# Start-up reordering of the decoder layer: input loads, first K sums, first layer norm, dt projection, and the scan lead constant

A Trainium2 kernel in raw Bass, reviewed for correctness before it was run.

## The reference

~~~python
import numpy as np
import jax
import jax.numpy as jnp
def _softmax(x, axis=-1):
    return jax.nn.softmax(x, axis=axis)
def _gelu(x):
    return jax.nn.gelu(x, approximate=True)
def _silu(x):
    return jax.nn.silu(x)
def _sigmoid(x):
    return jax.nn.sigmoid(x)
def _layernorm(x, axis=-1, eps=1e-05):
    m = jnp.mean(x, axis=axis, keepdims=True)
    v = jnp.var(x, axis=axis, keepdims=True)
    return (x - m) / jnp.sqrt(v + eps)
def _scatter_add(tgt, idx, src, axis=0):
    return tgt.at[idx].add(src)
def _segment_sum(src, seg, n):
    return jax.ops.segment_sum(src, seg, n)
kernel_name = 'mk_decoder_preln_d1_seqx_r8_d7a0a1'
def setup_inputs(seed: int=0):
    np.random.seed(seed)
    _w = jnp.asarray
    def _rec_inputs():
        import jax
        import jax.numpy as jnp
        _rk = jax.random.key(seed)
        x = 7.22e-05 + 1 * jax.random.normal(jax.random.fold_in(_rk, 1), (8, 128, 512), jnp.float32)
        _lenS = 128 - jax.random.randint(jax.random.fold_in(_rk, 7), (8,), 0, max(1, 128 // 4) + 1, jnp.int32)
        _lenS2 = 128 - jax.random.randint(jax.random.fold_in(_rk, 8), (8,), 0, max(1, 128 // 4) + 1, jnp.int32)
        _ctx_4096P = jax.random.normal(jax.random.fold_in(_rk, 11), (8, 16, 512), jnp.float32)
        _ctx_4096c = jax.random.dirichlet(jax.random.fold_in(_rk, 511), 0.3 * jnp.ones((16,), jnp.float32), (8, 128))
        _ctx_4096t = jnp.einsum('bsk,bkd->bsd', _ctx_4096c, _ctx_4096P)
        _ctx_4096t = _ctx_4096t * jax.lax.rsqrt(jnp.mean(jnp.square(_ctx_4096t)) + 1e-12) * 0.953939
        ctx_4096 = 4.13588e-05 + 0.999923 * (_ctx_4096t + 0.3 * jax.random.normal(jax.random.fold_in(_rk, 611), (8, 128, 512), jnp.float32))
        _validS = jnp.arange(128)[None, :] < _lenS[:, None]
        _validS2 = jnp.arange(128)[None, :] < _lenS2[:, None]
        _causal = jnp.tril(jnp.ones((128, 128), dtype=bool))
        mask_BxSxS2_bk0 = jnp.logical_not(jnp.broadcast_to(_validS2[:, None, :], (8, 128, 128)))
        return (x, ctx_4096, mask_BxSxS2_bk0)
    x, ctx_4096, mask_BxSxS2_bk0 = _rec_inputs()
    def _L0_attn_setup():
        import jax, jax.numpy as jnp
        import numpy as np
        import math
        D_MODEL = 256
        D_STATE = 16
        EXPAND = 2
        D_INNER = D_MODEL * EXPAND
        DT_RANK = math.ceil(D_MODEL / 16)
        BATCH, SEQ_LEN = (2, 64)
        key = jax.random.key(seed)
        ks = jax.random.split(key, 6)
        x = jax.random.normal(ks[0], (BATCH, SEQ_LEN, D_INNER), dtype=jnp.float32)
        A_log = jnp.log(jax.random.uniform(ks[1], (D_INNER, D_STATE), minval=0.5, maxval=16.0, dtype=jnp.float32))
        D = jnp.ones((D_INNER,), dtype=jnp.float32)
        x_proj_w = 0.02 * jax.random.normal(ks[2], (DT_RANK + 2 * D_STATE, D_INNER), dtype=jnp.float32)
        dt_init_std = DT_RANK ** (-0.5)
        dt_proj_w = jax.random.uniform(ks[3], (D_INNER, DT_RANK), minval=-dt_init_std, maxval=dt_init_std, dtype=jnp.float32)
        dt = jnp.exp(jax.random.uniform(ks[4], (D_INNER,), dtype=jnp.float32) * (math.log(0.1) - math.log(0.001)) + math.log(0.001))
        dt = jnp.clip(dt, 0.0001, None)
        dt_proj_b = dt + jnp.log(-jnp.expm1(-dt))
        return {'x': x, 'A_log': A_log, 'D': D, 'x_proj_w': x_proj_w, 'dt_proj_w': dt_proj_w, 'dt_proj_b': dt_proj_b}
    _L0_attn_all = _L0_attn_setup()
    _L0_attn_in = {k: v for k, v in _L0_attn_all.items() if k in ('A_log', 'D', 'x_proj_w', 'dt_proj_w', 'dt_proj_b')}
    del _L0_attn_all
    def _L0_xattn_setup():
        import jax, jax.numpy as jnp
        import numpy as np
        B, LQ, LK, D, H, DH = (2, 128, 128, 512, 32, 128)
        EPS = 1e-05
        def _rmsnorm(x, weight):
            var = jnp.mean(jnp.square(x), axis=-1, keepdims=True)
            return x * jax.lax.rsqrt(var + EPS) * weight
        key = jax.random.key(seed)
        ks = jax.random.split(key, 8)
        scale = 0.02
        return {'hidden_states': jax.random.normal(ks[0], (B, LQ, D), jnp.float32), 'key_value_states': jax.random.normal(ks[1], (B, LK, D), jnp.float32), 'attention_mask': jax.random.randint(ks[2], (B, LQ, LK), 0, 2) > 0, 'position_bias': jax.random.normal(ks[3], (H, LQ, LK), jnp.float32), 'ln_weight': jnp.ones((D,), jnp.float32), 'w_q': jax.random.normal(ks[4], (H * DH, D), jnp.float32) * scale, 'w_k': jax.random.normal(ks[5], (H * DH, D), jnp.float32) * scale, 'w_v': jax.random.normal(ks[6], (H * DH, D), jnp.float32) * scale, 'w_out': jax.random.normal(ks[7], (D, H * DH), jnp.float32) * scale}
    _L0_xattn_all = _L0_xattn_setup()
    _L0_xattn_in = {k: v for k, v in _L0_xattn_all.items() if k in ('position_bias', 'ln_weight', 'w_q', 'w_k', 'w_v', 'w_out')}
    del _L0_xattn_all
    def _L0_ffn_setup():
        import jax, jax.numpy as jnp
        import numpy as np
        B_SZ, S, D_IN, D_OUT = (4, 512, 512, 512)
        E, R = (16, 16)
        key = jax.random.key(seed)
        ks = jax.random.split(key, 6)
        x = jax.random.normal(ks[0], (B_SZ, S, D_IN), dtype=jnp.float32)
        W = jax.random.normal(ks[1], (D_OUT, D_IN), dtype=jnp.float32) * (1.0 / np.sqrt(D_IN))
        b = jax.random.normal(ks[2], (D_OUT,), dtype=jnp.float32) * 0.01
        A = jax.random.normal(ks[3], (E, R, D_IN), dtype=jnp.float32) * (1.0 / np.sqrt(D_IN))
        Bw = jax.random.normal(ks[4], (E, D_OUT, R), dtype=jnp.float32) * (1.0 / np.sqrt(R))
        probs = jax.random.uniform(ks[5], (E,), dtype=jnp.float32)
        probs = probs / jnp.sum(probs)
        return {'x': x, 'W': W, 'b': b, 'A': A, 'B': Bw, 'probs': probs}
    _L0_ffn_all = _L0_ffn_setup()
    _L0_ffn_in = {k: v for k, v in _L0_ffn_all.items() if k in ('W', 'b', 'A', 'B', 'probs')}
    del _L0_ffn_all
    return {'x': x, 'ctx_4096': ctx_4096, 'mask_BxSxS2_bk0': mask_BxSxS2_bk0, 'L0_attn_A_log': _L0_attn_in['A_log'], 'L0_attn_D': _L0_attn_in['D'], 'L0_attn_x_proj_w': _L0_attn_in['x_proj_w'], 'L0_attn_dt_proj_w': _L0_attn_in['dt_proj_w'], 'L0_attn_dt_proj_b': _L0_attn_in['dt_proj_b'], 'L0_xattn_position_bias': _L0_xattn_in['position_bias'], 'L0_xattn_ln_weight': _L0_xattn_in['ln_weight'], 'L0_xattn_w_q': _L0_xattn_in['w_q'], 'L0_xattn_w_k': _L0_xattn_in['w_k'], 'L0_xattn_w_v': _L0_xattn_in['w_v'], 'L0_xattn_w_out': _L0_xattn_in['w_out'], 'L0_ffn_W': _L0_ffn_in['W'], 'L0_ffn_b': _L0_ffn_in['b'], 'L0_ffn_A': _L0_ffn_in['A'], 'L0_ffn_B': _L0_ffn_in['B'], 'L0_ffn_probs': _L0_ffn_in['probs']}
def reference(x, ctx_4096, mask_BxSxS2_bk0, L0_attn_A_log, L0_attn_D, L0_attn_x_proj_w, L0_attn_dt_proj_w, L0_attn_dt_proj_b, L0_xattn_position_bias, L0_xattn_ln_weight, L0_xattn_w_q, L0_xattn_w_k, L0_xattn_w_v, L0_xattn_w_out, L0_ffn_W, L0_ffn_b, L0_ffn_A, L0_ffn_B, L0_ffn_probs):
    import jax
    import jax.numpy as jnp
    def _L0_attn_ref(x, A_log, D, x_proj_w, dt_proj_w, dt_proj_b):
        import jax, jax.numpy as jnp
        import numpy as np
        import math
        D_MODEL = 256
        D_STATE = 16
        EXPAND = 2
        D_INNER = D_MODEL * EXPAND
        DT_RANK = math.ceil(D_MODEL / 16)
        BATCH, SEQ_LEN = (2, 64)
        A = -jnp.exp(A_log)
        xp = jnp.einsum('bld,rd->blr', x, x_proj_w)
        dt_in = xp[..., :DT_RANK]
        B = xp[..., DT_RANK:DT_RANK + D_STATE]
        C = xp[..., DT_RANK + D_STATE:]
        dt = jax.nn.softplus(jnp.einsum('blr,dr->bld', dt_in, dt_proj_w) + dt_proj_b)
        dA = jnp.exp(dt[..., None] * A)
        dBx = dt[..., None] * B[:, :, None, :] * x[..., None]
        def step(h, inp):
            dA_t, dBx_t, C_t = inp
            h = dA_t * h + dBx_t
            y = jnp.einsum('bdn,bn->bd', h, C_t)
            return (h, y)
        h0 = jnp.zeros((x.shape[0], D_INNER, D_STATE), dtype=x.dtype)
        _, ys = jax.lax.scan(step, h0, (jnp.moveaxis(dA, 1, 0), jnp.moveaxis(dBx, 1, 0), jnp.moveaxis(C, 1, 0)))
        y = jnp.moveaxis(ys, 0, 1) + D * x
        return y
    def _L0_xattn_ref(hidden_states, key_value_states, attention_mask, position_bias, ln_weight, w_q, w_k, w_v, w_out):
        import jax, jax.numpy as jnp
        import numpy as np
        B, LQ, LK, D, H, DH = (2, 128, 128, 512, 32, 128)
        EPS = 1e-05
        def _rmsnorm(x, weight):
            var = jnp.mean(jnp.square(x), axis=-1, keepdims=True)
            return x * jax.lax.rsqrt(var + EPS) * weight
        x = _rmsnorm(hidden_states, ln_weight)
        b, lq, _ = x.shape
        lk = key_value_states.shape[1]
        h_q = (x @ w_q.T).reshape(b, lq, H, DH)
        h_k = (key_value_states @ w_k.T).reshape(b, lk, H, DH)
        h_v = (key_value_states @ w_v.T).reshape(b, lk, H, DH)
        score = jnp.einsum('bqhd,bkhd->bhqk', h_q, h_k)
        score = score + position_bias[None]
        m = attention_mask[:, None]
        score = jnp.where(m, score, -jnp.inf)
        score = jax.nn.softmax(score, axis=-1)
        score = jnp.where(m, score, 0.0)
        attn = jnp.einsum('bhqk,bkhd->bqhd', score, h_v).reshape(b, lq, H * DH)
        out = attn @ w_out.T
        return hidden_states + out
    def _L0_ffn_ref(x, W, b, A, B, probs):
        import jax, jax.numpy as jnp
        import numpy as np
        B_SZ, S, D_IN, D_OUT = (4, 512, 512, 512)
        E, R = (16, 16)
        out = jnp.einsum('bsd,od->bso', x, W) + b
        h = jnp.einsum('bsd,erd->bser', x, A)
        contrib = jnp.einsum('bser,e,eor->bso', h, probs, B)
        return out + contrib
    x = x + _L0_attn_ref(_layernorm(x, axis=-1), L0_attn_A_log, L0_attn_D, L0_attn_x_proj_w, L0_attn_dt_proj_w, L0_attn_dt_proj_b)
    x = x + _L0_xattn_ref(_layernorm(x, axis=-1), ctx_4096, mask_BxSxS2_bk0, L0_xattn_position_bias, L0_xattn_ln_weight, L0_xattn_w_q, L0_xattn_w_k, L0_xattn_w_v, L0_xattn_w_out)
    x = x + _L0_ffn_ref(_layernorm(x, axis=-1), L0_ffn_W, L0_ffn_b, L0_ffn_A, L0_ffn_B, L0_ffn_probs)
    return x
_drawn_inputs = setup_inputs
def setup_inputs(seed=0):
    import zlib
    import numpy as np
    out = dict(_drawn_inputs(seed))
    spreads = {'L0_attn_D': (1.0, 0.2), 'L0_xattn_ln_weight': (1.0, 0.6)}
    factors = {'L0_attn_A_log': 5.424,
     'L0_attn_x_proj_w': 2.738,
     'L0_attn_dt_proj_w': 8.0,
     'L0_attn_dt_proj_b': 3.828,
     'L0_ffn_b': 29.916,
     'L0_ffn_probs': 3.138}
    for name, (base, spread) in spreads.items():
        noise = np.random.default_rng([zlib.crc32(name.encode()), seed]).standard_normal(out[name].shape)
        drawn = base * np.exp(spread * noise) if base else spread * noise
        out[name] = jnp.asarray(drawn.astype(out[name].dtype))
    for name, factor in factors.items():
        out[name] = (out[name] * factor).astype(out[name].dtype)
    return out
~~~

## The kernel before

This version passed the check below.

Parts that the change does not touch are left out, as marked.

~~~python
from contextlib import ExitStack
import concourse.bass as bass
from concourse import mybir
F32 = mybir.dt.float32
F32R = mybir.dt.float32r
BF16 = mybir.dt.bfloat16
U8 = mybir.dt.uint8
ALU = mybir.AluOpType
ACT = mybir.ActivationFunctionType
AX_X = mybir.AxisListType.X
P = 128
B = 8
S = 128
D = 512
C = D // P
T = B * S
H = 32
N = 16
R = 16
RX = R + 2 * N
G = 4
NG = H // G
HB = B // 2
HT = HB * S
KP = 2 * G
STEPS = 2 * H
TRI = 3
NSTEP = N * C
E = 16
ER = E * 16 // P
WARM = 24
KY = 6
KZ = 10
SUMS = 2 * G + B
SPAN = 16
LEAD = 4
PER = 10
EPS = 1e-5
MASKED = -1e30
def decoder_layer(nc, a):
    k_dram = nc.dram_tensor("k_scratch", (STEPS, P, HT), F32, kind="Internal").ap()
    v_dram = nc.dram_tensor("v_scratch", (STEPS, P, HT), F32, kind="Internal").ap()
    xp_dram = nc.dram_tensor("xp_scratch", (2, N, T), F32, kind="Internal").ap()
    v_dram_g = v_dram.rearrange("(q h) p x -> q p h x", h=G)
    with ExitStack() as whole:
        def sb(stack, name, shape, dt=F32, side="left"):
            return stack.enter_context(nc.sbuf_tensor(name, shape, dt, side=side))
        acc = whole.enter_context(nc.psum_tensor("acc", [P, 4, 512], F32))
        misc = whole.enter_context(nc.psum_tensor("misc", [P, 4, 512], F32))
        psQ, psS, psT, psO = (misc[:, i, :] for i in range(4))
        b_ps = [bank.rearrange("p a t -> p (a t)") for bank in (acc[:, 2:4, :], misc[:, 0:2, :])]
        h_ps = misc[:, 2:4, :].rearrange("p a t -> p (a t)")
        base = sb(whole, "base", [P, B, D])
        ident = sb(whole, "ident", [P, P])
        maskadd = sb(whole, "maskadd", [P, B, S], BF16)
        anykey = sb(whole, "anykey", [P, B])
        lnw = sb(whole, "lnw", [P, C])
        stats = sb(whole, "stats", [P, B, 6])
        mv = sb(whole, "mv", [P, B, 2])
        var = sb(whole, "var", [P, 2 * B])
        rstd = sb(whole, "rstd", [P, 2 * B])
        tmp8 = sb(whole, "tmp8", [P, 2 * B])
        with ExitStack() as low:
            ctx_hi = sb(low, "ctx_hi", [P, C, T], F32R, "right")
            ctx_lo = sb(low, "ctx_lo", [P, C, T], F32R, "right")
            wraw = sb(low, "wraw", [P, C, G * P], F32, "right")
            wk_hi = sb(low, "wk_hi", [P, C, G * P], F32R, "right")
            wk_lo = sb(low, "wk_lo", [P, C, G * P], F32R, "right")
            wv_hi = sb(low, "wv_hi", [P, C, G * P], F32R, "right")
            wv_lo = sb(low, "wv_lo", [P, C, G * P], F32R, "right")
            kst = [sb(low, f"kst{i}", [P, HT], F32, "right") for i in range(2)]
# ... lines 72 to 109 left out
        pt_sb = [sb(whole, f"pt_sb{i}", [P, HB, S]) for i in pair]
        bias = [sb(whole, f"bias{i}", [P, S]) for i in pair]
        bm = [sb(whole, f"bm{i}", [P, HB, S]) for i in pair]
        negm = [sb(whole, f"negm{i}", [P, HB]) for i in pair]
# ... lines 114 to 120 left out
        def sem(name):
            return whole.enter_context(nc.semaphore(name))
# ... lines 123 to 133 left out
        ffn_in, out_stored = sem("ffn_in"), sem("out_stored")
        ident_set, ident_done, mask_done = sem("ident_set"), sem("ident_done"), sem("mask_done")
        ctx_hi_done, ctx_lo_done = sem("ctx_hi_done"), sem("ctx_lo_done")
        wk_hi_0, wk_lo_0 = sem("wk_hi_0"), sem("wk_lo_0")
        w_hi_done, w_lo_done = sem("w_hi_done"), sem("w_lo_done")
        k_done, k_evac, v_done, v_evac = sem("k_done"), sem("k_evac"), sem("v_done"), sem("v_evac")
        ln_var, ln_log, ln_exp = sem("ln_var"), sem("ln_log"), sem("ln_exp")
# ... lines 141 to 154 left out
        mx_done, exp_done, rec_done, recv_done = sem("mx_done"), sem("exp_done"), sem("rec_done"), sem("recv_done")
        p_ready, t_done, pt_evac, pv_done = sem("p_ready"), sem("t_done"), sem("pt_evac"), sem("pv_done")
        ot_hi_done, ot_lo_done, o_done, x2_done = sem("ot_hi_done"), sem("ot_lo_done"), sem("o_done"), sem("x2_done")
        eb_done, weff_ps, weff_sum = sem("eb_done"), sem("weff_ps"), sem("weff_sum")
        weff_hi_done, weff_lo_done = sem("weff_hi_done"), sem("weff_lo_done")
        ln3_done, bias_added, zf_ps = sem("ln3_done"), sem("bias_added"), sem("zf_ps")
        zf_hi_done, zf_lo_done, f_done, out_ready = sem("zf_hi_done"), sem("zf_lo_done"), sem("f_done"), sem("out_ready")
        dve_chain = sem("dve_chain")
        block = whole.enter_context(nc.Block())
        def pipeline(eng, step, behind=lambda g: None):
            for g in range(4):
                step(g, g, 0)
                behind(g)
            with eng.Fori(2, H // 2 - 1) as i:
                for p in pair:
                    step(2 * i + p, p, 0)
            for g in range(H - 2, H + 4):
                step(g, g, g // H)
            with eng.Fori(H // 2 + 2, H - 1) as i:
                for p in pair:
                    step(2 * i + p, p, 1)
            for g in range(STEPS - 2, STEPS + 3):
                step(g, g, 1)
        def known(g):
            return isinstance(g, int)
        def runs(g):
            return not known(g) or 0 <= g < STEPS
        def in_count(g, p, n):
            return n * (g // 2 + 1) if known(g) else n // 2 * (g - p) + n
        @block.sync
        def _(sp):
            for c in range(C):
                sp.dma_start(wraw[:, c], a["wk"][0][:, c]).then_inc(ctx_in[c], 16)
                sp.dma_start(ctx_raw[:, c], a["ctxT"][:, c]).then_inc(ctx_in[c], 16)
            for i in range(2):
                sp.dma_start(w_tok[:, HB * i:HB * (i + 1)],
                             a["x"][HB * i:HB * (i + 1)].rearrange("b t d -> t b d")).then_inc(x_in[i], 16)
            for dst, src in ((negA, "A_log"), (dskip, "D"), (dtb, "dt_b"), (xpw, "xp_w"), (dtw, "dt_w"), (lnw, "ln_w")):
                sp.dma_start(dst[:], a[src]).then_inc(params_in, 16)
            sp.dma_start(maskraw[:], a["mask"].rearrange("b q k -> q b k")).then_inc(params_in, 16)
            def k_store(g, j):
                sp.wait_ge(k_evac, KP * g + j + 1)
                sp.dma_start(k_dram[H * (j % 2) + G * g + j // 2], kst[j % 2][:]).then_inc(k_stored[j % 2], 16)
            def v_store(g, q):
                sp.wait_ge(v_evac, B * g + 2 * q + 2)
                sp.dma_start(v_dram_g[NG * (q // 2) + g, :, :, 2 * P * (q % 2):2 * P * (q % 2 + 1)],
                             vst[q % 2][:, :, :, :].rearrange("p h b d -> p h (b d)")).then_inc(v_stored[q % 2], 16)
            def load_w(w_of_group, c):
                sp.dma_start(wraw[:, c], w_of_group[:, c]).then_inc(wraw_in, 16)
            def k_group(g, more, start=3):
                for j in range(KP):
                    k_store(g, j)
                    if more and start <= j < start + C:
                        if j == start:
                            sp.wait_ge(w_lo_done, 2 * g + 1)
                        load_w(a["wk"][g + 1], j - start)
            def v_group(g, more):
                for q in range(4):
                    v_store(g, q)
                    if more and 1 <= q < 3:
                        if q == 1:
                            sp.wait_ge(w_lo_done, 2 * g + 2)
                        for c in range(2 * (q - 1), 2 * q):
                            load_w(a["wv"][g + 1], c)
            for c in range(C):
                sp.wait_ge(wk_lo_0, c + 1)
                load_w(a["wv"][0], c)
            k_group(0, True, KP - C)
            v_group(0, True)
            sp.wait_ge(dt_ps, C)
            sp.wait_ge(xp_stored, 16)
            sp.dma_start(base[:], a["x"].rearrange("b t d -> t b d")).then_inc(x_again, 16)
            with sp.Fori(1, NG - 1) as g:
                k_group(g, True)
                v_group(g, True)
            def load_wq(h, p):
                sp.dma_start(wq_raw[p][:], a["wq"][h]).then_inc(wq_in[p], 16)
            def load_kb(g, h, p):
                sp.dma_start(k_sb[p][:], k_dram[g]).then_inc(kb_in[p], 16)
                sp.dma_start(bias[p][:], a["pbias"][h]).then_inc(kb_in[p], 16)
            for j in range(KY):
                k_store(NG - 1, j)
            sp.wait_ge(y_ready, NSTEP)
            for g in range(2):
                load_wq(g, g)
            for j in range(KY, KP):
                k_store(NG - 1, j)
            v_store(NG - 1, 0)
            for i in range(2):
                sp.wait_ge(k_stored[i], 16 * KP // 2 * NG)
            sp.wait_ge(v_stored[1], 16 * 2 * (NG - 1))
            sp.wait_ge(v_stored[0], 16 * 2 * (NG - 1) + 16)
# ... lines 247 to 288 left out
        @block.tensor
        def _(pe):
            def three(out, w_hi, w_lo, m_hi, m_lo, first, last):
                pe.matmul(out, w_hi, m_hi, start=first, stop=False)
                pe.matmul(out, w_hi, m_lo, start=False, stop=False)
                return pe.matmul(out, w_lo, m_hi, start=False, stop=last)
            def k_part(j, bank, c):
                hd, half = slice(j // 2 * P, (j // 2 + 1) * P), slice(j % 2 * HT, (j % 2 + 1) * HT)
                return three(acc[:, bank], wk_hi[:, c, hd], wk_lo[:, c, hd], ctx_hi[:, c, half], ctx_lo[:, c, half],
                             c == 0, c == C - 1)
            def k_sum(g, j):
                if j < 2:
                    pe.wait_ge(v_evac, B * g + j - 1)
                else:
                    pe.wait_ge(k_evac, KP * g + j - 1)
                for c in range(C):
                    mm = k_part(j, j % 2, c)
                mm.then_inc(k_done, 1)
            def v_sum(g, b):
                if b < 2:
                    pe.wait_ge(k_evac, KP * g + KP - 1 + b)
                else:
                    pe.wait_ge(v_evac, B * g + b - 1)
                tok = slice(b * S, (b + 1) * S)
                for c in range(C):
                    mm = three(acc[:, b % 2], ctx_hi[:, c, tok], ctx_lo[:, c, tok], wv_hi[:, c], wv_lo[:, c],
                               c == 0, c == C - 1)
                mm.then_inc(v_done, 1)
            pe.wait_ge(ident_done, 1)
            for i in range(WARM):
                pe.transpose(misc[:, i % 4, 0:P], ident[:], ident[:])
            for c in range(C):
                pe.wait_ge(ctx_hi_done, c + 1)
                for j in range(4):
                    w_part, m_part = slice(j // 2 * P, (j // 2 + 1) * P), slice(j % 2 * HT, (j % 2 + 1) * HT)
                    pe.matmul(acc[:, j], wk_hi[:, c, w_part], ctx_hi[:, c, m_part], start=(c == 0), stop=False)
                pe.wait_ge(ctx_lo_done, c + 1)
                pe.wait_ge(wk_lo_0, c + 1)
                for j in range(4):
                    w_part, m_part = slice(j // 2 * P, (j // 2 + 1) * P), slice(j % 2 * HT, (j % 2 + 1) * HT)
                    pe.matmul(acc[:, j], wk_hi[:, c, w_part], ctx_lo[:, c, m_part], start=False, stop=False)
                    mm = pe.matmul(acc[:, j], wk_lo[:, c, w_part], ctx_hi[:, c, m_part], start=False, stop=(c == C - 1))
                    if c == C - 1:
                        mm.then_inc(k_done, 1)
            def k_sum_0(j):
                pe.wait_ge(k_evac, j - 3 if j < 6 else j - 1)
                for c in range(C):
                    mm = k_part(j, j % 2, c)
                mm.then_inc(k_done, 1)
            def dt_proj(c):
                if c >= 2:
                    pe.wait_ge(sp_abs, c - 1)
                for half in range(2):
                    mm = pe.matmul(misc[:, 2 * (c % 2) + half], dtw[:, c * P:(c + 1) * P],
                                   xp_sb[0:R, half * HT:(half + 1) * HT], start=True, stop=True)
                mm.then_inc(dt_ps, 1)
            def x_chunk(c):
                if c >= 2:
                    pe.wait_ge(xt_evac, c)
                for b in range(B):
                    if c == 0:
                        pe.wait_ge(ln1_done, b + 1)
                    mm = pe.transpose(misc[:, 2 * min(c, 1) + b // HB, b % HB * S:(b % HB + 1) * S],
                                      w_tok[:, b, c * P:(c + 1) * P], ident[:])
                mm.then_inc(xt_ps, 1)
            def x_proj(c):
                pe.wait_ge(xt_evac, c + 1)
                for half in range(2):
                    mm = pe.matmul(misc[0:RX, half], xpw[:, c], y[:, c, half * HT:(half + 1) * HT],
                                   start=(c == 0), stop=(c == C - 1))
                if c == C - 1:
                    mm.then_inc(xp_ps, 1)
            k_sum_0(4)
            k_sum_0(5)
            x_chunk(0)
            x_chunk(1)
            k_sum_0(6)
            x_chunk(2)
            pe.wait_ge(params_in, 16 * 7)
            x_proj(0)
            x_proj(1)
            x_chunk(3)
            x_proj(2)
            x_proj(3)
            k_sum_0(7)
            pe.wait_ge(w_lo_done, 1)
            v_sum(0, 0)
            pe.wait_ge(xp_evac, 1)
            for c in range(2):
                dt_proj(c)
            v_sum(0, 1)
            for c in range(2, C):
                dt_proj(c)
            for b in range(2, B):
                v_sum(0, b)
            def k_group(g, js):
                pe.wait_ge(w_lo_done, 2 * g)
                for j in js:
                    k_sum(g, j)
            def v_group(g, bs=range(B)):
                pe.wait_ge(w_lo_done, 2 * g + 1)
                for b in bs:
                    v_sum(g, b)
            with pe.Fori(1, NG - 1) as g:
                k_group(g, range(KP))
                v_group(g)
            def last_sums(js):
                for j in js:
                    if j in (0, KP):
                        pe.wait_ge(w_lo_done, 2 * (NG - 1) + j // KP)
                    if j < KP:
                        k_sum(NG - 1, j)
                    else:
                        v_sum(NG - 1, j - KP)
            last_sums(range(KY))
            pe.wait_ge(y_ready, NSTEP)
            for b in range(B):
                if b >= 4:
                    pe.wait_ge(x1_done, b - 3)
                for c in range(C):
                    mm = pe.transpose(misc[:, b % 4, c * P:(c + 1) * P], y[:, c, b * S:(b + 1) * S], ident[:])
                mm.then_inc(yt_ps, 1)
            last_sums(range(KY, KZ))
            for c in range(C):
                if c >= 2:
                    pe.wait_ge(z_lo_done, c - 1)
                for b in range(B):
                    if c == 0:
                        pe.wait_ge(zn_done, b + 1)
                    mm = pe.transpose(misc[:, 2 * (c % 2) + b // HB, b % HB * S:(b % HB + 1) * S],
                                      w_tok[:, b, c * P:(c + 1) * P], ident[:])
                mm.then_inc(zt_ps, 1)
                last_sums([KZ + c])
# ... lines 422 to 431 left out
            def f_input(half, *free):
                bank = acc if half else misc
                for c in range(C):
                    pe.wait_ge(*free[c])
                    for b in range(HB):
                        if c == 0:
                            pe.wait_ge(ln3_done, half * HB + b + 1)
                        mm = pe.transpose(bank[:, c, b * S:(b + 1) * S], xn[:, half * HB + b, c * P:(c + 1) * P], ident[:])
                    mm.then_inc(zf_ps, 1)
            def step(g, par, half):
# ... lines 442 to 446 left out
                if runs(g):
                    tok = slice(half * HT, (half + 1) * HT)
                    pe.wait_ge(wq_lo_done, g + 1)
                    if not known(g) or g:
# ... lines 451 to 455 left out
                if runs(g - 2):
# ... lines 457 to 459 left out
                    for b in range(HB):
                        mm = pe.transpose(psT[:, b * S:(b + 1) * S], prob[p][:, b], ident[:])
                    mm.then_inc(t_done, 1)
                if runs(g - 1):
# ... lines 464 to 467 left out
                    for b in range(HB):
                        mm = pe.matmul(psS[:, b * S:(b + 1) * S], q_sb[1 - p][:, b * S:(b + 1) * S],
                                       k_sb[1 - p][:, b * S:(b + 1) * S], start=True, stop=True)
                    mm.then_inc(s_done, 1)
                if known(g) and STEPS <= g <= STEPS + 1:
                    weff_sum_of(2 * (g - STEPS) + 1)
                if runs(g - 3):
                    h = (g - 3) % H if known(g) else 1
                    q = 1 - p
                    if known(g) and g == 3:
                        pe.wait_ge(k_evac, KP * NG)
                        pe.wait_ge(v_evac, B * NG)
                    pe.wait_ge(ot_lo_done, g - 2)
                    pe.wait_ge(wo_lo_done, g - 2)
                    for b in range(HB):
                        tok = slice(b * S, (b + 1) * S)
                        if known(g) and g - 3 == H:
                            pe.wait_ge(x2_done, b + 1)
# ... lines 486 to 488 left out
                if runs(g - 2):
# ... lines 490 to 493 left out
                    for b in range(HB):
                        mm = pe.matmul(psO[:, b * S:(b + 1) * S], v_sb[p][:, b], pt_sb[p][:, b], start=True, stop=True)
                    mm.then_inc(pv_done, 1)
            def behind(g):
# ... lines 498 to 500 left out
            for half in range(2):
                if half:
                    f_input(1, *((x2_done, HB + c + 1) for c in range(C)))
                for b in range(half * HB, (half + 1) * HB):
                    if half:
                        pe.wait_ge(out_ready, b - HB + 1)
                    tok = slice(b * S, (b + 1) * S)
                    for c in range(C):
                        if b == half * HB:
# ... lines 510 to 516 left out
        def _(act):
            def inverse_root(n, part):
                act.wait_ge(ln_var, n)
                act.activation(tmp8[:, part], var[:, part], ACT.Ln).then_inc(ln_log, 1)
                act.wait_ge(ln_log, n)
                act.activation(rstd[:, part], tmp8[:, part], ACT.Exp, scale=-0.5).then_inc(ln_exp, 1)
            def split_w(m, hi):
                act.wait_ge(wraw_in, 16 * C * m)
                act.activation(hi[:], wraw[:], ACT.Copy).then_inc(w_hi_done, 1)
            def k_copy(g, j, first=False):
                act.wait_ge(k_done, KP * g + j + 1)
                if not first or j >= 2:
                    act.wait_ge(k_stored[j % 2], 16 * (KP // 2 * g + j // 2))
                bank = j if first and j < 4 else j % 2
                act.activation(kst[j % 2][:], acc[:, bank], ACT.Copy).then_inc(k_evac, 1)
            def v_copy(g, b, first=False):
                act.wait_ge(v_done, B * g + b + 1)
                q = b // 2
                if not first or q >= 2:
                    act.wait_ge(v_stored[q % 2], 16 * (2 * g + q // 2))
                act.activation(vst[q % 2][:, :, b % 2], acc[:, b % 2].rearrange("p (h d) -> p h d", d=P),
                               ACT.Copy).then_inc(v_evac, 1)
            def dA_exp(n, c):
                act.wait_ge(da_free, C * n + c + 1)
                act.activation(dA[c % 2][:, :, 1:S], dt_[:, c].rearrange("p (b s) -> p b s", s=S)[:, :, 1:S],
                               ACT.Exp, scale=negA[:, c, n:n + 1]).then_inc(da_ready, 1)
            def load_bc(n):
                if n >= TRI:
                    act.wait_ge(prod_done, C * (n - TRI + 1))
                    act.wait_ge(b_ready, n - TRI + 1)
                elif n == 2:
                    act.wait_ge(sp_done, C)
                act.dma_start(bc[n % TRI][:], xp_dram[:, n].partition_broadcast(P)).then_inc(bc_in[n % TRI], 16)
            def b_copy(n):
                act.wait_ge(bc_in[n % TRI], 16 * (n // TRI + 1))
                if n >= 2:
                    act.wait_ge(dbx_done, C * (n - 1))
                act.activation(b_ps[n % 2], bc[n % TRI][:, 0], ACT.Copy).then_inc(b_ready, 1)
            def exps(done, upto):
                for j in range(done, upto):
                    n, c = j // C, j % C
                    dA_exp(n, c)
                    if c == 2 and n + 2 < N:
                        load_bc(n + 2)
                    if c == 3 and n + 1 < N:
                        b_copy(n + 1)
                return max(done, upto)
            def due(s):
                return min(NSTEP, max(0, LEAD + PER * s // SPAN))
            for c in range(C):
                act.wait_ge(ctx_in[c], 32)
                act.activation(wk_hi[:, c], wraw[:, c], ACT.Copy).then_inc(wk_hi_0, 1)
                act.activation(ctx_hi[:, c], ctx_raw[:, c], ACT.Copy).then_inc(ctx_hi_done, 1)
            act.wait_ge(ident_done, 1)
            act.activation(anykey[:, 0:1], ident[:, 0:1], ACT.Ln, bias=1.0)
            for j in range(2):
                k_copy(0, j, True)
            inverse_root(1, slice(0, B))
            for j in range(2, 5):
                k_copy(0, j, True)
            split_w(1, wv_hi)
            k_copy(0, 5, True)
            def x_copy(c):
                act.wait_ge(xt_ps, c + 1)
                act.activation(y[:, c].rearrange("p (h t) -> p h t", t=HT), misc[:, 2 * min(c, 1):2 * min(c, 1) + 2],
                               ACT.Copy).then_inc(xt_evac, 1)
            x_copy(0)
            x_copy(1)
            k_copy(0, 6, True)
            x_copy(2)
            x_copy(3)
            act.wait_ge(params_in, 16 * 7)
            act.activation(negA[:], negA[:], ACT.Exp).then_inc(a_exp, 1)
            act.wait_ge(a_exp, 1)
            act.activation(negA[:], negA[:], ACT.Copy, scale=-1.0).then_inc(a_neg, 1)
            act.wait_ge(xp_ps, 1)
            act.activation(xp_sb[0:RX, :].rearrange("p (h t) -> p h t", t=HT), misc[0:RX, 0:2], ACT.Copy).then_inc(xp_evac, 1)
            act.wait_ge(xp_evac, 1)
            act.dma_start(xp_dram.rearrange("a n t -> (a n) t"), xp_sb[R:RX, :]).then_inc(xp_stored, 16)
            k_copy(0, 7, True)
            split_w(2, wk_hi)
            v_copy(0, 0, True)
            def softplus_exp(c):
                act.wait_ge(sp_max, c + 1)
                act.activation(w[:, c].rearrange("p (h t) -> p h t", t=HT), misc[:, 2 * (c % 2):2 * (c % 2) + 2], ACT.Abs,
                               bias=dtb[:, c:c + 1]).then_inc(sp_abs, 1)
                act.wait_ge(sp_abs, c + 1)
                act.activation(w[:, c], w[:, c], ACT.Exp, scale=-1.0).then_inc(sp_exp, 1)
            def softplus_log(c):
                act.wait_ge(sp_exp, c + 1)
                act.activation(u[:, c], w[:, c], ACT.Ln, bias=1.0).then_inc(sp_log, 1)
            for n in range(2):
                act.wait_ge(xp_stored, 16)
                load_bc(n)
            softplus_exp(0)
            softplus_exp(1)
            v_copy(0, 1, True)
            softplus_exp(2)
            softplus_exp(3)
            softplus_log(0)
            v_copy(0, 2, True)
            softplus_log(1)
            softplus_log(2)
            softplus_log(3)
            v_copy(0, 3, True)
            b_copy(0)
            act.wait_ge(a_neg, 1)
            emitted = exps(0, 2)
            for c in range(C):
                act.wait_ge(u_done, c + 1)
                act.activation(y[:, c], y[:, c], ACT.Copy, scale=dskip[:, c:c + 1]).then_inc(y0_done, 1)
            for b in range(4, B):
                emitted = exps(emitted, due(b - B))
                v_copy(0, b, True)
            for g in range(1, NG):
                for i in range(SUMS if g < NG - 1 else KZ - 2):
                    if i == 1:
                        act.wait_ge(v_done, B * g)
                        split_w(2 * g + 1, wv_hi)
                    if i == KP and g < NG - 1:
                        act.wait_ge(k_done, KP * g + KP)
                        split_w(2 * g + 2, wk_hi)
                    emitted = exps(emitted, due(SPAN * (g - 1) + i))
                    if i < KP:
                        k_copy(g, i)
                    else:
                        v_copy(g, i - KP)
            def last_copies(js):
                for j in js:
                    if j < KP:
                        k_copy(NG - 1, j)
                    else:
                        v_copy(NG - 1, j - KP)
            inverse_root(2, slice(0, 2 * B))
            last_copies(range(KZ - 2, KZ))
            def split_wq(g, p):
                act.wait_ge(wq_in[p], in_count(g, p, 16))
                if not known(g) or g > 1:
                    act.wait_ge(q_done, g - 1)
                act.activation(wq_hi[p][:], wq_raw[p][:], ACT.Copy).then_inc(wq_hi_done, 1)
            def split_wo(g, p):
                act.wait_ge(wo_in[p], in_count(g, p, 16))
                if not known(g) or g > 1:
# ... lines 660 to 669 left out
            def step(g, par, half):
# ... lines 671 to 682 left out
                if runs(g - 1):
                    q = 1 - p
                    act.wait_ge(mx_done, g)
                    for b in range(HB):
                        last = act.activation(prob[q][:, b], prob[q][:, b], ACT.Exp, bias=negm[q][:, b:b + 1],
                                              accum_out=psum[q][:, b:b + 1])
                    last.then_inc(exp_done, 1)
# ... lines 690 to 694 left out
                if known(g) and g == STEPS - 2:
                    inverse_root(3, slice(0, HB))
                if known(g) and g == STEPS:
                    high_weff(range(2))
# ... lines 699 to 705 left out
            pipeline(act, step, behind)
            high_weff(range(3, C))
            for half in range(2):
                bank = acc if half else misc
                for c in range(C):
                    act.wait_ge(zf_ps, C * half + c + 1)
                    act.activation(zf_hi[:, c, half * HT:(half + 1) * HT], bank[:, c], ACT.Copy).then_inc(zf_hi_done, 1)
                if half == 0:
                    inverse_root(4, slice(HB, B))
        @block.vector
        def _(dve):
            links = [0]
            def link(ins):
                links[0] += 1
                ins.then_inc(dve_chain, 1)
                dve.wait_ge(dve_chain, links[0])
            def moments(tile, bs):
                for b in bs:
                    last = dve.bn_stats(stats[:, b], tile[:, b])
                link(last)
                for b in bs:
                    last = dve.bn_aggr(mv[:, b], stats[:, b])
                link(last)
            def refine(n, part):
                dve.wait_ge(ln_exp, n)
                link(dve.tensor_tensor(tmp8[:, part], rstd[:, part], rstd[:, part], ALU.mult))
                link(dve.tensor_tensor(tmp8[:, part], tmp8[:, part], var[:, part], ALU.mult))
                link(dve.tensor_scalar(tmp8[:, part], tmp8[:, part], -0.5, 1.5, ALU.mult, ALU.add))
                link(dve.tensor_tensor(rstd[:, part], rstd[:, part], tmp8[:, part], ALU.mult))
            def norm(out, tile, b):
                return dve.tensor_scalar(out, tile, mv[:, b, 0:1], rstd[:, b:b + 1], ALU.subtract, ALU.mult)
            for c in range(C):
                dve.wait_ge(ctx_hi_done, c + 1)
                dve.tensor_tensor(ctx_lo[:, c], ctx_raw[:, c], ctx_hi[:, c].bitcast(F32), ALU.subtract).then_inc(ctx_lo_done, 1)
            everyone = slice(0, B)
            for i in range(2):
                dve.wait_ge(x_in[i], 16)
                moments(w_tok, range(HB * i, HB * (i + 1)))
            dve.tensor_scalar(var[:, 0:B], mv[:, :, 1], EPS, None, ALU.add).then_inc(ln_var, 1)
            refine(1, everyone)
            for b in range(B):
                norm(w_tok[:, b], w_tok[:, b], b).then_inc(ln1_done, 1)
            dve.wait_ge(params_in, 16 * 7)
            dve.tensor_scalar(maskadd[:], maskraw[:], 1.0, -MASKED, ALU.subtract, ALU.mult).then_inc(mask_done, 1)
            dve.tensor_reduce(anykey[:], maskraw[:], AX_X, ALU.max).then_inc(mask_done, 1)
            def softplus_max(c):
                dve.wait_ge(dt_ps, c + 1)
                dve.tensor_scalar(dt_[:, c].rearrange("p (h t) -> p h t", t=HT), misc[:, 2 * (c % 2):2 * (c % 2) + 2],
                                  dtb[:, c:c + 1], 0.0, ALU.add, ALU.max).then_inc(sp_max, 1)
            def rest_of_one(c):
                e, v = w[:, c], v_tile[c]
                dve.wait_ge(sp_exp, c + 1)
                link(dve.tensor_scalar(v, e, 1.0, -1.0, ALU.add, ALU.add))
                dve.tensor_tensor(v, e, v, ALU.subtract).then_inc(sp_rest, 1)
            def softplus_sum(c):
                v = v_tile[c]
                dve.wait_ge(sp_rest, c + 1)
                dve.wait_ge(sp_log, c + 1)
                link(dve.tensor_tensor(v, v, u[:, c], ALU.add))
                dve.tensor_tensor(dt_[:, c], dt_[:, c], v, ALU.add).then_inc(sp_done, 1)
            v_tile = [dA[c][:, :, :].rearrange("p b s -> p (b s)") for c in range(2)] + [bc[2][:, c] for c in range(2)]
            softplus_max(0)
            softplus_max(1)
            rest_of_one(0)
            softplus_max(2)
            rest_of_one(1)
            softplus_max(3)
            rest_of_one(2)
            rest_of_one(3)
            for c in range(C):
                softplus_sum(c)
                if c < 2:
                    dve.wait_ge(sp_done, c + 1)
                    dve.memset(dA[c][:, :, 0:1], 0.0).then_inc(da_free, 1)
# ... lines 780 to 823 left out
            dve.tensor_scalar(var[:, B:2 * B], mv[:, :, 1], 1.0 + EPS, EPS * EPS, ALU.mult, ALU.add).then_inc(ln_var, 1)
            refine(2, slice(0, 2 * B))
            for b in range(B):
                dve.tensor_scalar(w_tok[:, b], base[:, b], mv[:, b, 0:1], rstd[:, B + b:B + b + 1], ALU.subtract,
# ... lines 828 to 839 left out
            def step(g, par, half):
                p = par % 2
                if runs(g - 2):
# ... lines 843 to 845 left out
                    dve.wait_ge(rec_done, g - 1)
                    dve.tensor_tensor(rec[p][:], rec[p][:], anykey[:, sh * HB:(sh + 1) * HB], ALU.mult).then_inc(recv_done, 1)
                    dve.wait_ge(recv_done, g - 1)
                    dve.tensor_tensor(prob[p][:], prob[p][:], rec[p][:, :].unsqueeze(2).to_broadcast([P, HB, S]),
# ... lines 850 to 856 left out
                if runs(g - 1):
# ... lines 858 to 863 left out
                    dve.wait_ge(sb_done, g)
                    dve.tensor_reduce(negm[q][:], prob[q][:], AX_X, ALU.max, negate=True).then_inc(mx_done, 1)
                if known(g):
                    if g - 3 == H - 1:
# ... lines 868 to 892 left out
            def moments_3(half):
                part = slice(half * HB, (half + 1) * HB)
                dve.wait_ge(x2_done, (half + 1) * HB)
                moments(base, range(half * HB, (half + 1) * HB))
                dve.tensor_scalar(var[:, part], mv[:, part, 1], EPS, None, ALU.add).then_inc(ln_var, 1)
            def norm_3(bs):
                if bs[0] % HB == 0:
                    refine(3 + bs[0] // HB, slice(bs[0], bs[0] + HB))
                for b in bs:
                    norm(xn[:, b], base[:, b], b).then_inc(ln3_done, 1)
# ... lines 903 to 923 left out
        def _(pool):
            pool.memset(ident[:], 0.0).then_inc(ident_set, 1)
            pool.wait_ge(ident_set, 1)
            pool.affine_select(out=ident[:], in_=ident[:], compare_op=ALU.not_equal, fill=1.0, base=0,
                               pattern=[[-1, P]], channel_multiplier=1).then_inc(ident_done, 1)
            for c in range(C):
                pool.wait_ge(wk_hi_0, c + 1)
                pool.tensor_tensor(wk_lo[:, c], wraw[:, c], wk_hi[:, c].bitcast(F32), ALU.subtract).then_inc(wk_lo_0, 1)
            def low_w(m, hi, lo):
                pool.wait_ge(w_hi_done, m)
                pool.tensor_tensor(lo[:], wraw[:], hi[:].bitcast(F32), ALU.subtract).then_inc(w_lo_done, 1)
            def add_y(j):
                c = j % C
# ... lines 937 to 939 left out
                pool.tensor_tensor(y[:, c], y[:, c], w[:, c], ALU.add).then_inc(y_ready, 1)
            low_w(1, wv_hi, wv_lo)
            low_w(2, wk_hi, wk_lo)
            added = 0
            for m in range(3, 2 * NG):
                for j in range(added, LEAD + PER * (m - 3) // 2):
                    add_y(j)
                added = LEAD + PER * (m - 3) // 2
                low_w(m, wv_hi if m % 2 else wk_hi, wv_lo if m % 2 else wk_lo)
            for j in range(added, NSTEP):
                add_y(j)
# ... lines 951 to 954 left out
            def step(g, par, half):
# ... lines 956 to 958 left out
                if runs(g):
# ... lines 960 to 963 left out
                    if not known(g) or g >= 2:
                        pool.wait_ge(sb_done, g - 1)
                    pool.tensor_tensor(bm[p][:], bias[p][:, :].unsqueeze(1).to_broadcast([P, HB, S]),
                                       maskadd[:, sh * HB:(sh + 1) * HB], ALU.add).then_inc(bm_done, 1)
                if runs(g - 2):
# ... lines 969 to 985 left out
def kernel(**inputs):
# ... lines 987 to 1019 left out
    for name, v in arrays.items():
        v = np.ascontiguousarray(v)
        given[f"in_{name}"] = v
        a[name] = nc.dram_tensor(f"in_{name}", v.shape, mybir.dt.from_np(v.dtype), kind="ExternalInput").ap()
    a["out"] = nc.dram_tensor("out_x", x.shape, F32, kind="ExternalOutput").ap()
# ... lines 1025 to 1028 left out
~~~

## The change

The change brings the selective scan forward by loading `x` and the parameters ahead of most of the context, and by running the first layer norm, the transposes and the x/dt projections between the four chunks of the first K sums. The start-up sequences are rearranged to match: `first_sums(c)` on the tensor engine, `low_ctx(c)` on the vector engine, and later K and V copies on the scalar engine. Since the scan now begins earlier relative to the K/V sums, `LEAD` goes from 4 to 6, so that two more scan steps are in hand when group 1 starts.

~~~diff
--- before.py
+++ after.py
@@ -32,9 +32,9 @@
 KY = 6
 KZ = 10
 SUMS = 2 * G + B
 SPAN = 16
-LEAD = 4
+LEAD = 6
 PER = 10
 EPS = 1e-5
 MASKED = -1e30
 def decoder_layer(nc, a):
@@ -182,17 +182,20 @@
         def in_count(g, p, n):
             return n * (g // 2 + 1) if known(g) else n // 2 * (g - p) + n
         @block.sync
         def _(sp):
-            for c in range(C):
+            def load_ctx(c):
                 sp.dma_start(wraw[:, c], a["wk"][0][:, c]).then_inc(ctx_in[c], 16)
                 sp.dma_start(ctx_raw[:, c], a["ctxT"][:, c]).then_inc(ctx_in[c], 16)
             for i in range(2):
                 sp.dma_start(w_tok[:, HB * i:HB * (i + 1)],
                              a["x"][HB * i:HB * (i + 1)].rearrange("b t d -> t b d")).then_inc(x_in[i], 16)
+            load_ctx(0)
             for dst, src in ((negA, "A_log"), (dskip, "D"), (dtb, "dt_b"), (xpw, "xp_w"), (dtw, "dt_w"), (lnw, "ln_w")):
                 sp.dma_start(dst[:], a[src]).then_inc(params_in, 16)
             sp.dma_start(maskraw[:], a["mask"].rearrange("b q k -> q b k")).then_inc(params_in, 16)
+            for c in range(1, C):
+                load_ctx(c)
             def k_store(g, j):
                 sp.wait_ge(k_evac, KP * g + j + 1)
                 sp.dma_start(k_dram[H * (j % 2) + G * g + j // 2], kst[j % 2][:]).then_inc(k_stored[j % 2], 16)
             def v_store(g, q):
@@ -316,9 +319,9 @@
                 mm.then_inc(v_done, 1)
             pe.wait_ge(ident_done, 1)
             for i in range(WARM):
                 pe.transpose(misc[:, i % 4, 0:P], ident[:], ident[:])
-            for c in range(C):
+            def first_sums(c):
                 pe.wait_ge(ctx_hi_done, c + 1)
                 for j in range(4):
                     w_part, m_part = slice(j // 2 * P, (j // 2 + 1) * P), slice(j % 2 * HT, (j % 2 + 1) * HT)
                     pe.matmul(acc[:, j], wk_hi[:, c, w_part], ctx_hi[:, c, m_part], start=(c == 0), stop=False)
@@ -357,30 +360,30 @@
                     mm = pe.matmul(misc[0:RX, half], xpw[:, c], y[:, c, half * HT:(half + 1) * HT],
                                    start=(c == 0), stop=(c == C - 1))
                 if c == C - 1:
                     mm.then_inc(xp_ps, 1)
-            k_sum_0(4)
-            k_sum_0(5)
+            first_sums(0)
             x_chunk(0)
             x_chunk(1)
-            k_sum_0(6)
-            x_chunk(2)
             pe.wait_ge(params_in, 16 * 7)
             x_proj(0)
+            x_chunk(2)
             x_proj(1)
             x_chunk(3)
             x_proj(2)
             x_proj(3)
-            k_sum_0(7)
-            pe.wait_ge(w_lo_done, 1)
-            v_sum(0, 0)
+            first_sums(1)
             pe.wait_ge(xp_evac, 1)
             for c in range(2):
                 dt_proj(c)
-            v_sum(0, 1)
-            for c in range(2, C):
-                dt_proj(c)
-            for b in range(2, B):
+            first_sums(2)
+            dt_proj(2)
+            first_sums(3)
+            dt_proj(3)
+            for j in range(4, KP):
+                k_sum_0(j)
+            pe.wait_ge(w_lo_done, 1)
+            for b in range(B):
                 v_sum(0, b)
             def k_group(g, js):
                 pe.wait_ge(w_lo_done, 2 * g)
                 for j in js:
@@ -562,41 +565,30 @@
                         b_copy(n + 1)
                 return max(done, upto)
             def due(s):
                 return min(NSTEP, max(0, LEAD + PER * s // SPAN))
+            act.wait_ge(ident_done, 1)
+            act.activation(anykey[:, 0:1], ident[:, 0:1], ACT.Ln, bias=1.0)
             for c in range(C):
+                if c == 1:
+                    inverse_root(1, slice(0, B))
                 act.wait_ge(ctx_in[c], 32)
                 act.activation(wk_hi[:, c], wraw[:, c], ACT.Copy).then_inc(wk_hi_0, 1)
                 act.activation(ctx_hi[:, c], ctx_raw[:, c], ACT.Copy).then_inc(ctx_hi_done, 1)
-            act.wait_ge(ident_done, 1)
-            act.activation(anykey[:, 0:1], ident[:, 0:1], ACT.Ln, bias=1.0)
-            for j in range(2):
-                k_copy(0, j, True)
-            inverse_root(1, slice(0, B))
-            for j in range(2, 5):
-                k_copy(0, j, True)
-            split_w(1, wv_hi)
-            k_copy(0, 5, True)
             def x_copy(c):
                 act.wait_ge(xt_ps, c + 1)
                 act.activation(y[:, c].rearrange("p (h t) -> p h t", t=HT), misc[:, 2 * min(c, 1):2 * min(c, 1) + 2],
                                ACT.Copy).then_inc(xt_evac, 1)
-            x_copy(0)
-            x_copy(1)
-            k_copy(0, 6, True)
-            x_copy(2)
-            x_copy(3)
+            for c in range(C):
+                x_copy(c)
             act.wait_ge(params_in, 16 * 7)
             act.activation(negA[:], negA[:], ACT.Exp).then_inc(a_exp, 1)
             act.wait_ge(a_exp, 1)
             act.activation(negA[:], negA[:], ACT.Copy, scale=-1.0).then_inc(a_neg, 1)
             act.wait_ge(xp_ps, 1)
             act.activation(xp_sb[0:RX, :].rearrange("p (h t) -> p h t", t=HT), misc[0:RX, 0:2], ACT.Copy).then_inc(xp_evac, 1)
             act.wait_ge(xp_evac, 1)
             act.dma_start(xp_dram.rearrange("a n t -> (a n) t"), xp_sb[R:RX, :]).then_inc(xp_stored, 16)
-            k_copy(0, 7, True)
-            split_w(2, wk_hi)
-            v_copy(0, 0, True)
             def softplus_exp(c):
                 act.wait_ge(sp_max, c + 1)
                 act.activation(w[:, c].rearrange("p (h t) -> p h t", t=HT), misc[:, 2 * (c % 2):2 * (c % 2) + 2], ACT.Abs,
                                bias=dtb[:, c:c + 1]).then_inc(sp_abs, 1)
@@ -604,29 +596,36 @@
                 act.activation(w[:, c], w[:, c], ACT.Exp, scale=-1.0).then_inc(sp_exp, 1)
             def softplus_log(c):
                 act.wait_ge(sp_exp, c + 1)
                 act.activation(u[:, c], w[:, c], ACT.Ln, bias=1.0).then_inc(sp_log, 1)
+            softplus_exp(0)
+            softplus_exp(1)
             for n in range(2):
                 act.wait_ge(xp_stored, 16)
                 load_bc(n)
-            softplus_exp(0)
-            softplus_exp(1)
-            v_copy(0, 1, True)
             softplus_exp(2)
             softplus_exp(3)
+            k_copy(0, 0, True)
+            k_copy(0, 1, True)
             softplus_log(0)
-            v_copy(0, 2, True)
             softplus_log(1)
+            split_w(1, wv_hi)
             softplus_log(2)
             softplus_log(3)
-            v_copy(0, 3, True)
+            k_copy(0, 2, True)
+            k_copy(0, 3, True)
             b_copy(0)
             act.wait_ge(a_neg, 1)
             emitted = exps(0, 2)
+            k_copy(0, 4, True)
+            k_copy(0, 5, True)
             for c in range(C):
                 act.wait_ge(u_done, c + 1)
                 act.activation(y[:, c], y[:, c], ACT.Copy, scale=dskip[:, c:c + 1]).then_inc(y0_done, 1)
-            for b in range(4, B):
+            k_copy(0, 6, True)
+            k_copy(0, 7, True)
+            split_w(2, wk_hi)
+            for b in range(B):
                 emitted = exps(emitted, due(b - B))
                 v_copy(0, b, True)
             for g in range(1, NG):
                 for i in range(SUMS if g < NG - 1 else KZ - 2):
@@ -733,19 +732,22 @@
                 link(dve.tensor_scalar(tmp8[:, part], tmp8[:, part], -0.5, 1.5, ALU.mult, ALU.add))
                 link(dve.tensor_tensor(rstd[:, part], rstd[:, part], tmp8[:, part], ALU.mult))
             def norm(out, tile, b):
                 return dve.tensor_scalar(out, tile, mv[:, b, 0:1], rstd[:, b:b + 1], ALU.subtract, ALU.mult)
-            for c in range(C):
+            def low_ctx(c):
                 dve.wait_ge(ctx_hi_done, c + 1)
                 dve.tensor_tensor(ctx_lo[:, c], ctx_raw[:, c], ctx_hi[:, c].bitcast(F32), ALU.subtract).then_inc(ctx_lo_done, 1)
             everyone = slice(0, B)
             for i in range(2):
                 dve.wait_ge(x_in[i], 16)
                 moments(w_tok, range(HB * i, HB * (i + 1)))
             dve.tensor_scalar(var[:, 0:B], mv[:, :, 1], EPS, None, ALU.add).then_inc(ln_var, 1)
+            low_ctx(0)
             refine(1, everyone)
             for b in range(B):
                 norm(w_tok[:, b], w_tok[:, b], b).then_inc(ln1_done, 1)
+            for c in range(1, C):
+                low_ctx(c)
             dve.wait_ge(params_in, 16 * 7)
             dve.tensor_scalar(maskadd[:], maskraw[:], 1.0, -MASKED, ALU.subtract, ALU.mult).then_inc(mask_done, 1)
             dve.tensor_reduce(anykey[:], maskraw[:], AX_X, ALU.max).then_inc(mask_done, 1)
             def softplus_max(c):
~~~

## The check

The check is the build for the chip, then a run in the instruction-level simulator with its race detector on. The run must end, and the outputs must be finite and agree with the reference within bounds. The ways it can end:

A. it passes
B. a data race: two accesses to the same memory (SBUF, PSUM or DRAM) that nothing orders, a PSUM bank conflict among them
C. a semaphore race: a wait that different increments can meet, or an increment or clear that is not ordered with a wait and can change what the wait sees
D. deadlock or hang: instructions wait on each other for ever, whether the build finds the cycle, the simulator stops, or the run times out
E. NaN or inf turns up in an output or on the way
F. wrong values: finite, but they differ from the reference by more than the check allows
G. a read of memory that was never written or still holds another tile's data, or an access out of bounds
H. the build refuses the kernel: no space, an operand or instruction that the hardware rules do not allow, or a check of the builder such as low-precision accumulation
I. the chip stops the program with an error

## The review, before the run

**Scan pacing, `LEAD` (least trust).** The constant has two users.

The scalar engine uses `due(s)`, which is clamped: `min(NSTEP, max(0, LEAD + PER * s // SPAN))`. It reaches 64 at s = 93 and stays there.

The Pool engine uses the bare expression: `for j in range(added, LEAD + PER * (m - 3) // 2): add_y(j)`, with m from 3 to `2 * NG - 1` = 15.
- Bounds with `LEAD` = 4: 4, 9, 14, …, 59, and 4 + 60 = 64 at m = 15. That is exactly `NSTEP` = N·C = 64, so no clamp was needed.
- Bounds with `LEAD` = 6: 6, 11, …, 61 at m = 14, and 66 at m = 15. Pool therefore emits `add_y(64)` and `add_y(65)` ahead of `low_w(15)`. The closing `range(added, NSTEP)` is empty and corrects nothing.

Each `add_y` must follow a scan product in `w[:, c]`. Its wait lies in omitted lines, but `prod_done` counts one per step (`load_bc` waits for `C * (n - TRI + 1)`). A wait for 65 cannot be met when the scan produces 64.

Pool then stands still before `low_w(15)`, and `w_lo_done` stays at 14. The tensor engine passes `y_ready >= 64` and the y transposes. In `last_sums(range(KY, KZ))` it stops at j = `KP`, on `w_lo_done >= 2 * 7 + 1 = 15`. V copies, V stores and cross-attention never follow. If the omitted wait somehow let the extra adds through, y chunks 0 and 1 would take stale products and the values would be wrong.

**Pacing before the end.** For m = 3, `add_y(0..5)` needs six exps, and `due(0)` = 6 is emitted before `k_copy(1, 0)`. For m = 4 the bound is 11, and `due(8)` = 11. No earlier cycle.

**Start-up waits.**
- `low_ctx(0)` needs `ctx_hi_done` 1, which the scalar engine gives before `inverse_root(1)`; `refine(1)` needs `ln_exp` 1 after that. No cycle.
- `x_chunk(0)` needs `ln1_done` 8, which comes before `low_ctx(1..3)`.
- `dt_proj(2)` and `dt_proj(3)` wait for `sp_abs` 1 and 2; `softplus_exp(0)` and `(1)` precede them. Safe.
- `params_in` is always awaited in full: 7 × 16.

**PSUM.**
- `x_chunk(0)` uses misc banks 0–1, later chunks banks 2–3. `x_proj(0)` waits for `xt_evac` 1, `x_chunk(2)` for 2. Moving `x_chunk(2)` between two projections touches different banks.
- `dt_proj(0)` reuses banks 0–1 after `xp_evac`; `dt_proj(1)` reuses 2–3 after `x_proj(3)` waited for `xt_evac` 4.
- acc banks 0–3 stay open across the interleaved work, which writes only misc. `k_sum_0(4..7)` waits for `k_evac` 1, 2, 5, 6; `v_sum(0, 0)` and `(0, 1)` wait for 7 and 8.
- `b_copy(0)` writes acc banks 2–3 after `k_copy(0, 2)` and `(0, 3)` on the same engine.

**Weights.** `wraw[:, c]` is reloaded after `wk_lo_0`. `split_w(2, wk_hi)` follows `k_copy(0, 7)`, hence `k_done` 8. The `kst` copies wait for `k_stored`. Safe.

**SBUF overlays.** The visible sizes suggest that `ctx_raw` shares memory with a scan buffer whose allocation is omitted. `low_ctx(1..3)` now runs after the layer norm. An overlay on `u` or `bc` would still be ordered, through `sp_max`. An overlay of chunk 1, 2 or 3 on `y`, or on the memory of `xp_sb`, would race with `x_copy` or the projection copy. This cannot be closed from the shown lines and is the main alternative.

**Numerics.** The arithmetic and the accumulation order of the chunks are unchanged. The early Ln into `anykey` still precedes the vector engine's `tensor_reduce` through `ln_exp`.

Chances: A 6%, B 11%, C 2%, D 74%, E 1%, F 4%, G 1%, H 1%, I 0%.

Forecast: D.

## The result

The version failed with a data race.

~~~text
RaceCondition: Single-core race (core 0)
WRITE(acc) without proper synchronization with prior op READ(acc) which is Activation instruction #37, but this WRITE is only synchronized with Activation instructions through #31.
Prior Instruction I-2469 : ACT Activation wait:S[k_stored0]>=16 out=[dt.float32@kst0_set:[[512, 128], [1, 512]]] in=[dt.float32@acc_set+1024:[[2048, 128], [1, 512]], 0, 1, 0] func=ActivationFunctionType.Copy  update:S[k_evac]++1
Current Instruction I-2474 : ACT Activation wait:S[bc_in0]>=16 out=[dt.float32@acc_set+1024:[[2048, 128], [1, 1024]]] in=[dt.float32@bc0_set:[[2048, 128], [1, 1024]], 0, 1, 0] func=ActivationFunctionType.Copy  update:S[b_ready]++1
~~~

## The repair

A later version passed the same check. Against the failing version:

~~~diff
--- before.py
+++ after.py
@@ -27,19 +27,19 @@
 TRI = 3
 NSTEP = N * C
 E = 16
 ER = E * 16 // P
 WARM = 24
 KY = 6
 KZ = 10
 SUMS = 2 * G + B
 SPAN = 16
-LEAD = 6
+LEAD = 4
 PER = 10
 EPS = 1e-5
 MASKED = -1e30
 def decoder_layer(nc, a):
     k_dram = nc.dram_tensor("k_scratch", (STEPS, P, HT), F32, kind="Internal").ap()
     v_dram = nc.dram_tensor("v_scratch", (STEPS, P, HT), F32, kind="Internal").ap()
     xp_dram = nc.dram_tensor("xp_scratch", (2, N, T), F32, kind="Internal").ap()
     v_dram_g = v_dram.rearrange("(q h) p x -> q p h x", h=G)
     with ExitStack() as whole:
@@ -607,18 +607,19 @@
             k_copy(0, 0, True)
             k_copy(0, 1, True)
             softplus_log(0)
             softplus_log(1)
             split_w(1, wv_hi)
             softplus_log(2)
             softplus_log(3)
             k_copy(0, 2, True)
             k_copy(0, 3, True)
+            act.wait_ge(k_evac, 4)
             b_copy(0)
             act.wait_ge(a_neg, 1)
             emitted = exps(0, 2)
             k_copy(0, 4, True)
             k_copy(0, 5, True)
             for c in range(C):
                 act.wait_ge(u_done, c + 1)
                 act.activation(y[:, c], y[:, c], ACT.Copy, scale=dskip[:, c:c + 1]).then_inc(y0_done, 1)
             k_copy(0, 6, True)
~~~

## Which parts matter

Each of these was run through the same check:

- only the part of the repair at lines 36 to 36 (from `LEAD = 6`) of the failing version: failed with a data race, as before
- only the part of the repair at lines 616 to 616 (from `b_copy(0)`) of the failing version: deadlocked ("DeadlockException: Deadlock detected! / simulate(): machine quiescent with 14 timeline(s) still parked — deadlock: /   core 0 I-1249: parked on SemWait { wait: SyncWait { sync_type: semaphore, id: 135, ant_name: Some("w_lo_done"), wait_mode: sem_ge_imm, wait_value: Some(15), wait_reg: None }, receive_overhead_ns: 12 }")

## Why

**The pair.** I-2469 reads `acc_set+1024` over 512 elements into `kst0` and waits for `k_stored0` >= 16. That is `k_copy(0, 2, True)`. Its bank is 2, its target is `kst[0]`, and its wait is `16 * (KP // 2 * 0 + 1)` = 16. I-2474 writes `acc_set+1024` over 1024 elements and waits for `bc_in0` >= 16. That is `b_copy(0)`, because `b_ps[0]` is `acc[:, 2:4, :]`. The scan's broadcast B lands on the PSUM that still holds first K sums 2 and 3.

**What ordered it before.** In the old order the last copy ahead of `b_copy(0)` was `v_copy(0, 3, True)`, which waits for `v_done` >= 4. The tensor engine reaches that count only after `v_sum(0, 0)` and `v_sum(0, 1)` have waited for `k_evac` >= 7 and 8. The scalar engine thus had proof, by way of the tensor engine, that its own K copies had finished. No line next to `b_copy(0)` stated this.

**What the change removed.** The new order puts `k_copy(0, 2, True)` and `k_copy(0, 3, True)` directly before `b_copy(0)`, and moves all V copies and K copies 4 to 7 after it. `b_copy(0)` waits only for `bc_in[0]`, since its `dbx_done` wait applies to n >= 2.

The best evidence left is the wait of `k_copy(0, 3)` on `k_stored[1]` >= 16. That store was issued after `k_evac` >= 2, so it proves completion through `k_copy(0, 1)` and no further.

The numbers in the message agree. Count the scalar engine's instructions from 1, with its three DMA starts included: `k_copy(0, 0)` and `(0, 1)` are #30 and #31, and `k_copy(0, 2)` is #37. "Synchronized … through #31" is exactly that store's reach. By the same count `k_copy(0, 3)`, which reads bank 3, is unproven too, but the message names only the first reader.

**The cure.** `act.wait_ge(k_evac, 4)` before `b_copy(0)` makes the scalar engine wait for the completion of copies 0 to 3. In the shown lines only K copies raise `k_evac`, and they run in order, so 4 cannot be met otherwise. This is a real order between the reads and the write, not a silencing of the check.

**The second fault.** `LEAD` has nothing to do with the race: with only `LEAD` put back to 4, the run failed with the same kind of race. With only the wait added, the run deadlocked, parked on `w_lo_done` >= 15.

Pool's bound `LEAD + PER * (m - 3) // 2` is not clamped. At m = 15 it is 6 + 60 = 66, against `NSTEP` = 64. Pool's code therefore places `add_y(64)` and `add_y(65)` before `low_w(15)`, whose increment is the fifteenth.

The only shown wait for 15 is the tensor engine's, in `last_sums(range(KY, KZ))` at j = `KP`, after its `y_ready` wait. So the tensor engine waits for `low_w(15)`, which stands behind two additions for scan steps that do not exist. With `LEAD` = 4 the bound is exactly 64. Both parts of the repair are needed. The race is met first because `b_copy(0)` belongs to start-up.

**Not settled.** The waits inside `add_y` are in left-out lines, so what Pool itself was parked on is inferred. Clamping Pool's bound with `min(NSTEP, …)` while keeping `LEAD` = 6 is not run.

## On a chip

The stall behind `LEAD` is a wait that no increment meets, so a chip would be expected to hang on it as well. From the race, harm looks unlikely, but nothing shown measures a same-engine write after a read on ScalarE. The Trainium skill's "ScalarE: Activation LUTs" gives about 93 ns of overlap between back-to-back ACTIVATEs and 0.833 ns per element. `k_copy(0, 3)`, with 512 elements or roughly 427 ns, stands between the reported pair, and `b_copy(0)` reaches bank 3 only after its own first 512 elements.

## The review in hindsight

The step that went wrong is "`b_copy(0)` writes acc banks 2–3 after `k_copy(0, 2)` and `(0, 3)` on the same engine." It found the right buffer, writer and readers, then took program order on the scalar engine as completion.

The printed code argues against that assumption. The same engine waits on its own results in `act.wait_ge(ln_log, n)`, `act.wait_ge(a_exp, 1)` and `act.wait_ge(sp_abs, c + 1)`. Asking which wait before `b_copy(0)` implies `k_evac` >= 4 would have found none. The strongest is `k_stored[1]`, which implies 2. The old order had `v_done` >= 4, which implied 8. The chance it gave to B was placed mainly on a possible SBUF overlay, not on this pair.

The `LEAD` analysis was right about a second, real fault. The arithmetic 66 against 64, the stall before `low_w(15)` and the wait for 15 at j = `KP` match the deadlock of the run that fixed only the race. It lost because the race lies in start-up and is reported first.

## What to carry to other kernels

When instructions are reordered, list every buffer that two compute instructions of one engine (scalar, vector or Pool) share and at least one of them writes, and name the wait or explicit drain that proves the first complete; for this write after a read, the check did not accept program order on the scalar engine. Such proof can be borrowed from an unrelated wait through another engine, as `v_done` implied `k_evac` here, and moving that wait away removes it silently. When a pacing constant changes, evaluate every expression that uses it at the last trip, and compare clamped and unclamped uses. A late fault found in a change does not rule out an earlier one.
